# A change to a kernel

A Trainium2 kernel in raw Bass. Each change is traced through the code before it is run; then its result is given, and at the end why.

## The inputs

From the reference program:

~~~python
kernel_name = 'mk_rec_standalone_d1_rec_r8_6c65bb'
~~~

The reference program's inputs, by name, type and shape:

~~~text
r_dense_x: float32 [512, 13]
r_cat_idx: int32 [512, 26]
L0_rec_emb_table: float32 [26, 12500, 128]
L0_rec_Wd1: float32 [13, 512]
L0_rec_bd1: float32 [512]
L0_rec_Wd2: float32 [512, 256]
L0_rec_bd2: float32 [256]
L0_rec_Wdf: float32 [256, 128]
L0_rec_bdf: float32 [128]
L0_rec_Wt1: float32 [479, 1024]
L0_rec_bt1: float32 [1024]
L0_rec_Wt2: float32 [1024, 1024]
L0_rec_bt2: float32 [1024]
L0_rec_Wt3: float32 [1024, 512]
L0_rec_bt3: float32 [512]
L0_rec_Wt4: float32 [512, 256]
L0_rec_bt4: float32 [256]
L0_rec_Wo: float32 [256, 1]
L0_rec_bo: float32 [1]
~~~

## The kernel

This version passes the check below.

~~~python
import concourse.bass as bass
from concourse import mybir
from contextlib import ExitStack
F32 = mybir.dt.float32
F32R = mybir.dt.float32r
I32 = mybir.dt.int32
U32 = mybir.dt.uint32
ALU = mybir.AluOpType
ACT = mybir.ActivationFunctionType
P = 128
N_CAT, N_CONT, E, VOCAB = 26, 13, 128, 12500
BATCH = 512
TILES = BATCH // P
BOT = [N_CONT, 512, 256, E]
NZ = N_CAT + 1
HALF = NZ // 2
PAIRS = NZ * HALF
PAIR_CHUNKS = 3
IC = NZ // PAIR_CHUNKS
PC = IC * HALF
TOP = [PAIRS + E, 1024, 1024, 512, 256]
M1, M2, M3 = (n // P for n in TOP[1:4])
HALF2 = TOP[2] // 2
Q = 4
GROUPS = P // Q
NZE = NZ + NZ % 2
GRAM_M = 32 * (Q - 1) + NZE
ROUND = 4
ROUNDS = GROUPS // ROUND
ZG = 4
Z_GROUPS = [(f, min(ZG, N_CAT - f)) for f in range(0, N_CAT, ZG)]
NG = len(Z_GROUPS)
FEATURE_SLOTS = (1, 17)
GRAM_SLOTS = (20, 6 * M1 - 2)
SPLIT_LOADS = M1 + M2 // 2
COLS = {}
_at = 0
for _name, _n in (("bd1", 4), ("bd2", 2), ("bdf", 1), ("bt1", M1), ("bt2", M2), ("bt3", M3), ("bo", 1)):
    COLS[_name] = _at
    _at += _n
N_SMALL = _at
def at_least(engine, sem, n):
    if n > 0:
        engine.wait_ge(sem, n)
def build(nc, x_t, cat_idx, emb, small, rows4, wd1, wd2, wdf, wt1, wt2, wt3, wt4, out):
    ctx = ExitStack()
    with ctx:
        def sb(name, shape, dt=F32, where=ctx):
            return where.enter_context(nc.sbuf_tensor(name, shape, dt))
        def pb(name, shape, dt=F32):
            return ctx.enter_context(nc.psum_tensor(name, shape, dt))
        def sem(name):
            return ctx.enter_context(nc.semaphore(name))
        w1 = sb("w1", [P, PAIR_CHUNKS, TOP[1]])
        w2h = sb("w2h", [P, M1, TOP[2]], F32R)
        w3h = sb("w3h", [P, M2, TOP[3]], F32R)
        with ExitStack() as whole:
            w2 = sb("w2", [P, M1, TOP[2]], where=whole)
            w3 = sb("w3", [P, M2, TOP[3]], where=whole)
        w2l = sb("w2l", [P, M1, TOP[2]], F32R)
        w3l = sb("w3l", [P, M2, TOP[3]], F32R)
        w4 = sb("w4", [P, M3, TOP[4]])
        sm = sb("sm", [P, N_SMALL])
        b4_wo = sb("b4_wo", [P, 2, TOP[4]])
        rows = sb("rows", [P, N_CAT, E])
        zt = sb("zt", [P, GROUPS, 2, Q, 32], F32R)
        s_ij = sb("s_ij", [P, NZ, GROUPS])
        raw = sb("raw", [P, 2, HALF2])
        xt = sb("xt", [P, PAIR_CHUNKS, P])
        dense_t = sb("dense_t", [P, BATCH])
        pre = sb("pre", [P, M1, BATCH])
        ident = sb("ident", [P, P])
        row_of = sb("row_of", [P, TILES, N_CAT], I32)
        act = sb("act", [P, 4, P])
        a3 = sb("a3", [P, M3, P])
        logits = sb("logits", [P, TILES])
        probs = sb("probs", [P, TILES])
        table_warm = sb("table_warm", [P, 1])
        with ExitStack() as start:
            with ExitStack() as first:
                wdf_sb = sb("wdf_sb", [P, 2, BOT[3]], where=first)
                idx = sb("idx", [P, TILES, N_CAT], I32, where=first)
                idx_clip = sb("idx_clip", [P, TILES, N_CAT], I32, where=first)
                idx_neg = sb("idx_neg", [P, TILES, N_CAT], I32, where=first)
                base = sb("base", [P, TILES, N_CAT], I32, where=first)
            xb = sb("xb", [P, NZ + HALF, 32], where=start)
            xw = sb("xw", [P, HALF, 2, HALF], where=start)
            xp = sb("xp", [P, NZ, HALF], where=start)
            sb("gap", [P, 2 * M1 * P - 32 * (NZ + HALF) - 2 * HALF * HALF - PAIRS], where=start)
            w1d = sb("w1d", [P, TOP[1]], where=start)
            wd2_sb = sb("wd2_sb", [P, 4, BOT[2]], where=start)
        a1h = sb("a1h", [P, M1, P], F32R)
        a1l = sb("a1l", [P, M1, P], F32R)
        a2h = sb("a2h", [P, M2, P], F32R)
        a2l = sb("a2l", [P, M2, P], F32R)
        xc = act[:].rearrange("p a b -> p (a b)")[0:N_CONT, :]
        wd1_sb = a3[:].rearrange("p a b -> p (a b)")[0:N_CONT, :]
        h1 = pre[:, 0:4, :]
        h2 = pre[:, 4:6, :]
        z4 = s_ij[:].rearrange("p j g -> p (j g)")[:, 0:2 * TOP[4]].rearrange("p (h n) -> p h n", h=2)
        tp = pb("tp", [P, 2, 512])
        gp = pb("gp", [P, 4, 512])
        mp = pb("mp", [P, 2, 512])
        idx_in = sem("idx_in")
        bottom_in = sem("bottom_in")
        small_in = sem("small_in")
        wd2_in = sem("wd2_in")
        w1d_in = sem("w1d_in")
        w1_in = [sem(f"w1_in{c}") for c in range(PAIR_CHUNKS)]
        w4_in = sem("w4_in")
        rows4_in = sem("rows4_in")
        w_in = [sem(f"w_in{n}") for n in range(SPLIT_LOADS)]
        base_made = sem("base_made")
        ident_made = sem("ident_made")
        zeroed = sem("zeroed")
        idx_step = sem("idx_step")
        gathered = [sem(f"gathered{g}") for g in range(NG)]
        bot_ready = sem("bot_ready")
        bot_out = sem("bot_out")
        pre_ready = sem("pre_ready")
        pre_out = sem("pre_out")
        w_hi = sem("w_hi")
        w_lo = sem("w_lo")
        ft_ready = sem("ft_ready")
        zt_hi = sem("zt_hi")
        zt_lo = sem("zt_lo")
        gram_ready = sem("gram_ready")
        ex_half = sem("ex_half")
        ex_done = sem("ex_done")
        xb_ready = sem("xb_ready")
        xw_ready = sem("xw_ready")
        xp_ready = sem("xp_ready")
        pairs_ready = sem("pairs_ready")
        xt_ready = sem("xt_ready")
        l1_ready = sem("l1_ready")
        l1_out = sem("l1_out")
        a1_hi = sem("a1_hi")
        a2_hi = sem("a2_hi")
        a_lo = sem("a_lo")
        l2_ready = sem("l2_ready")
        l3_ready = sem("l3_ready")
        raw_ready = sem("raw_ready")
        turned = sem("turned")
        relu_act = sem("relu_act")
        relu_dve = sem("relu_dve")
        a3_ready = sem("a3_ready")
        l4_ready = sem("l4_ready")
        z4_ready = sem("z4_ready")
        logits_ready = sem("logits_ready")
        probs_ready = sem("probs_ready")
        out_done = sem("out_done")
        def bias(name, m):
            return sm[:, COLS[name] + m:COLS[name] + m + 1]
        def l1_bank(m):
            return gp[:, m % 5, 0:P] if m % 5 < 4 else mp[:, 0, 0:P]
        def gram_banks(t, r):
            return gp[:, 2 * (r % 2):2 * (r % 2) + 2, :] if t else tp[:, 0:2, :] if r % 3 == 2 else gp[:, 2 * (r % 3):2 * (r % 3) + 2, :]
        def blocks(a, t, r, q):
            n = 2 * Q * NZE
            pairs = gram_banks(t, r)[32 * q:32 * q + NZ, :, 0:2 * n].rearrange("p k (g c) -> p k g c", g=2)
            return pairs[:, :, :, NZE * (Q * a + q):NZE * (Q * a + q) + NZ]
        def sums(r, q):
            return s_ij[32 * q:32 * q + NZ, :, ROUND * r:ROUND * (r + 1)].rearrange("p j (k g) -> p k g j", k=2)
        def zt_features(part, g):
            f0, nf = Z_GROUPS[g]
            return zt[:, :, part, :, f0:f0 + nf].rearrange("p g q f -> p f q g")
        def transposed(g):
            nf = Z_GROUPS[g][1]
            return gp[:, g % 4, 0:nf * P].rearrange("p (f q g) -> p f q g", f=nf, q=Q)
        def zt_dense(part):
            return zt[:, :, part, :, N_CAT].rearrange("p g q -> p q g")
        def dense(t):
            return dense_t[:, t * P:(t + 1) * P].rearrange("p (q g) -> p q g", q=Q)
        def split_weights(n):
            if n < M1:
                return [w[:, n, :] for w in (w2, w2h, w2l)]
            k = 2 * (n - M1)
            return [w[:, k:k + 2, :].rearrange("p k n -> p (k n)") for w in (w3, w3h, w3l)]
        block = ctx.enter_context(nc.Block())
        @block.sync
        def _(sp):
            sp.dma_start(idx[:], cat_idx.rearrange("(t p) c -> p t c", p=P)).then_inc(idx_in, 16)
            sp.dma_start(wd1_sb[:], wd1).then_inc(bottom_in, 16)
            sp.dma_start(xc[:], x_t).then_inc(bottom_in, 16)
            sp.dma_start(sm[:], small).then_inc(small_in, 16)
            sp.dma_start(wd2_sb[:], wd2.rearrange("(k p) n -> p k n", p=P)).then_inc(wd2_in, 16)
            sp.dma_start(wdf_sb[:], wdf.rearrange("(k p) n -> p k n", p=P)).then_inc(wd2_in, 16)
            def load_to_split(n):
                dst = split_weights(n)[0]
                if n < M1:
                    src = wt2[n * P:(n + 1) * P, :]
                else:
                    k = 2 * (n - M1)
                    src = wt3[k * P:(k + 2) * P, :].rearrange("(k p) n -> p k n", p=P)
                    dst = dst.rearrange("p (k n) -> p k n", k=2)
                sp.dma_start(dst, src).then_inc(w_in[n], 16)
            load_to_split(0)
            sp.dma_start(w1d[:], wt1[PAIRS:PAIRS + E, :]).then_inc(w1d_in, 16)
            for n in range(1, M1):
                if n >= 3:
                    sp.wait_ge(w_in[n - 2], 16)
                load_to_split(n)
            for c in range(PAIR_CHUNKS):
                if c < 2:
                    sp.wait_ge(w_in[M1 - 2 + c], 16)
                else:
                    sp.wait_ge(w1_in[0], 16)
                sp.dma_start(w1[0:PC, c, :], wt1[c * PC:(c + 1) * PC, :]).then_inc(w1_in[c], 16)
            sp.wait_ge(gathered[NG - 1], 16 * Z_GROUPS[NG - 1][1])
            for n in range(M1, SPLIT_LOADS):
                load_to_split(n)
            sp.dma_start(w4[:], wt4.rearrange("(k p) n -> p k n", p=P)).then_inc(w4_in, 16)
            sp.dma_start(b4_wo[:].rearrange("p a n -> p (a n)"),
                         bass.AP(tensor=rows4.tensor, offset=rows4.offset, ap=[[0, P], [1, 2 * TOP[4]]])).then_inc(rows4_in, 16)
            for t in range(TILES):
                sp.wait_ge(probs_ready, t + 1)
                sp.dma_start(out[t * P:(t + 1) * P, :], probs[:, t:t + 1]).then_inc(out_done, 16)
            sp.wait_ge(out_done, 16 * TILES)
        @block.gpsimd
        def _(pool):
            pool.iota(base[:], pattern=[[0, TILES], [VOCAB, N_CAT]], base=0, channel_multiplier=0).then_inc(base_made, 1)
            pool.memset(ident[:], 0.0).then_inc(ident_made, 1)
            pool.wait_ge(ident_made, 1)
            pool.affine_select(out=ident[:], in_=ident[:], compare_op=ALU.not_equal, fill=1.0, base=0,
                               pattern=[[-1, P]], channel_multiplier=1).then_inc(ident_made, 1)
            pool.wait_ge(idx_step, 4)
            for t in range(TILES):
                for g, (f0, nf) in enumerate(Z_GROUPS):
                    if t >= 1:
                        pool.wait_ge(ft_ready, NG * (t - 1) + g + 1)
                    for f in range(f0, f0 + nf):
                        pool.indirect_dma_start(
                            out=rows[:, f, :], out_offset=None, in_=emb.rearrange("c v e -> (c v) e"),
                            in_offset=bass.IndirectOffsetOnAxis(ap=row_of[:, t, f:f + 1].bitcast(U32), axis=0),
                        ).then_inc(gathered[g], 16)
        @block.tensor
        def _(pe):
            def bottom():
                pe.wait_ge(bottom_in, 32)
                n = 0
                for m in range(4):
                    at_least(pe, bot_out, n - 1)
                    pe.matmul(mp[:, n % 2, :], wd1_sb[:, m * P:(m + 1) * P], xc[:], start=True, stop=True).then_inc(bot_ready, 1)
                    n += 1
                pe.wait_ge(wd2_in, 32)
                for m in range(2):
                    at_least(pe, bot_out, n - 1)
                    for k in range(4):
                        if m == 0:
                            pe.wait_ge(bot_out, k + 1)
                        last = pe.matmul(mp[:, n % 2, :], wd2_sb[:, k, m * P:(m + 1) * P], h1[:, k, :], start=(k == 0), stop=(k == 3))
                    last.then_inc(bot_ready, 1)
                    n += 1
                for k in range(2):
                    pe.wait_ge(bot_out, 4 + k + 1)
                    last = pe.matmul(mp[:, n % 2, :], wdf_sb[:, k, :], h2[:, k, :], start=(k == 0), stop=(k == 1))
                last.then_inc(bot_ready, 1)
            def dense_products(m):
                if m == 0:
                    pe.wait_ge(bot_out, 7)
                elif m >= 2:
                    pe.wait_ge(pre_out, m - 1)
                pe.matmul(mp[:, (m + 1) % 2, :], w1d[:, m * P:(m + 1) * P], dense_t[:], start=True, stop=True).then_inc(pre_ready, 1)
            def transpose_feature(t, f):
                g, n = f // ZG, f % ZG
                if n == 0:
                    pe.wait_ge(gathered[g], 16 * Z_GROUPS[g][1] * (t + 1))
                    if g >= 4:
                        pe.wait_ge(zt_lo, (1 + NG) * t + 1 + g - 3)
                    elif t >= 1:
                        pe.wait_ge(l1_out, M1 * (t - 1) + min(6 + g, M1))
                feature = pe.transpose(gp[:, g % 4, n * P:(n + 1) * P], rows[:, f, :], ident[:])
                if n == Z_GROUPS[g][1] - 1:
                    feature.then_inc(ft_ready, 1)
            def gram(t, g):
                r, k = g // ROUND, g % ROUND
                if g == 0:
                    pe.wait_ge(zt_lo, (1 + NG) * (t + 1))
                before = r - (2 if t else 3)
                if k == 0 and before >= 0:
                    pe.wait_ge(ex_done, ROUNDS * t + before + 1)
                n = 2 * Q * NZE
                last = pe.matmul(gram_banks(t, r)[0:GRAM_M, k // 2, n * (k % 2):n * (k % 2 + 1)],
                                 zt[:, g, 0, :, :].rearrange("p q f -> p (q f)")[:, 0:GRAM_M], zt[:, g, :, :, 0:NZE], start=True, stop=True)
                if k == ROUND - 1:
                    last.then_inc(gram_ready, 1)
            def transpose_pairs(t):
                pe.wait_ge(xp_ready, 2 * (t + 1))
                at_least(pe, relu_act, 4 * t)
                for c in range(PAIR_CHUNKS):
                    src = xp[:, IC * c:IC * (c + 1), :].rearrange("p i d -> p (i d)")
                    last = pe.transpose(tp[0:PC, 0, c * P:(c + 1) * P], src, ident[:])
                last.then_inc(pairs_ready, 1)
            def layer_1(t, m):
                if m == 0:
                    pe.wait_ge(xt_ready, t + 1)
                if m == 4 and t == 0:
                    pe.wait_ge(pre_out, M1)
                if m >= 5:
                    pe.wait_ge(l1_out, M1 * t + m - 4)
                for k in range(PAIR_CHUNKS):
                    last = pe.matmul(l1_bank(m), w1[0:PC, k, m * P:(m + 1) * P], xt[0:PC, k, :], start=(k == 0), stop=(k == PAIR_CHUNKS - 1))
                last.then_inc(l1_ready, 1)
            def product(o, ah, al, wh, wl, k, n, cols, between, lo=0):
                pe.matmul(o, ah[:, k, :], wh[:, k, cols], start=(k == 0), stop=False)
                between()
                pe.matmul(o, ah[:, k, :], wl[:, k, cols], start=False, stop=False)
                between()
                if lo > 0:
                    pe.wait_ge(a_lo, lo)
                last = pe.matmul(o, al[:, k, :], wh[:, k, cols], start=False, stop=(k == n - 1))
                if k < n - 1:
                    between()
                return last
            def turn(t, h):
                pe.wait_ge(raw_ready, 3 * t + h + 1)
                if h == 1:
                    pe.wait_ge(relu_act, 4 * t + 2)
                    pe.wait_ge(relu_dve, 4 * t + 2)
                for c in range(4):
                    o = tp[:, c // 2, (c % 2) * P:(c % 2 + 1) * P] if h < 2 else tp[:, 1, c * P:(c + 1) * P]
                    last = pe.transpose(o, raw[:, h % 2, c * P:(c + 1) * P], ident[:])
                last.then_inc(turned, 1)
            def layer_2(t):
                slot = [0]
                def next_steps():
                    for step, steps, (first, last) in ((transpose_feature, N_CAT, FEATURE_SLOTS), (gram, GROUPS, GRAM_SLOTS)):
                        n, slots = slot[0] - first, last - first
                        if 0 <= n < slots and t + 1 < TILES:
                            for s in range(n * steps // slots, (n + 1) * steps // slots):
                                step(t + 1, s)
                    slot[0] += 1
                if t == 0:
                    pe.wait_ge(w_lo, M1)
                for h in range(2):
                    if h == 0:
                        pe.wait_ge(l1_out, M1 * t + 5)
                    else:
                        at_least(pe, z4_ready, t)
                    for k in range(M1):
                        lo = 0
                        if h == 0 and k % 2 == 0:
                            pe.wait_ge(a1_hi, 4 * t + k // 2 + 1)
                            lo = 8 * t + k // 2 + 1
                        if h == 1 and k == 4:
                            turn(t, 0)
                        last = product(mp[:, h, :], a1h, a1l, w2h, w2l, k, M1, slice(h * HALF2, (h + 1) * HALF2), next_steps, lo)
                    last.then_inc(l2_ready, 1)
            def layer_3(t):
                if t == 0:
                    pe.wait_ge(w_lo, SPLIT_LOADS)
                for k in range(M2):
                    if k == 2:
                        turn(t, 1)
                    if k == 6 and t + 1 < TILES:
                        transpose_pairs(t + 1)
                    lo = 0
                    if k % 2 == 0:
                        pe.wait_ge(a2_hi, 4 * t + k // 2 + 1)
                        lo = 8 * t + 4 + k // 2 + 1
                    last = product(mp[:, 0, :], a2h, a2l, w3h, w3l, k, M2, slice(0, TOP[3]), lambda: None, lo)
                last.then_inc(l3_ready, 1)
            def layer_4(t):
                if t == 0:
                    pe.wait_ge(w4_in, 16)
                for k in range(M3):
                    pe.wait_ge(a3_ready, M3 * t + k + 1)
                    last = pe.matmul(mp[:, 1, 0:TOP[4]], a3[:, k, :], w4[:, k, :], start=(k == 0), stop=(k == M3 - 1))
                last.then_inc(l4_ready, 1)
            bottom()
            pe.wait_ge(ident_made, 2)
            pe.wait_ge(w1d_in, 16)
            for f in range(4 * ZG):
                transpose_feature(0, f)
            for m in range(4):
                dense_products(m)
            for g in range(4, NG):
                for f in range(g * ZG, g * ZG + Z_GROUPS[g][1]):
                    transpose_feature(0, f)
                if g < 6:
                    dense_products(g)
            for g in range(GROUPS):
                gram(0, g)
            for m in range(6, M1):
                dense_products(m)
            transpose_pairs(0)
            for c in range(PAIR_CHUNKS):
                pe.wait_ge(w1_in[c], 16)
            for t in range(TILES):
                for m in range(M1):
                    if t >= 1 and m == 2:
                        turn(t - 1, 2)
                    if t >= 1 and m == 5:
                        layer_4(t - 1)
                    layer_1(t, m)
                layer_2(t)
                layer_3(t)
            turn(TILES - 1, 2)
            layer_4(TILES - 1)
        @block.scalar
        def _(sc):
            def split_hi(n):
                weights, high, _ = split_weights(n)
                sc.wait_ge(w_in[n], 16)
                sc.copy(high, weights).then_inc(w_hi, 1)
            def bottom_out(n):
                name, m, dst = (("bd1", n, h1[:, n, :]) if n < 4 else ("bd2", n - 4, h2[:, n - 4, :]) if n < 6 else ("bdf", 0, dense_t[:]))
                sc.wait_ge(bot_ready, n + 1)
                sc.activation(dst, mp[:, n % 2, :], ACT.Relu, bias=bias(name, m)).then_inc(bot_out, 1)
            def dense_products_out(m):
                sc.wait_ge(pre_ready, m + 1)
                sc.activation(pre[:, m, :], mp[:, (m + 1) % 2, :], ACT.Identity, bias=bias("bt1", m)).then_inc(pre_out, 1)
            def dense_feature(t):
                sc.wait_ge(bot_out, 7)
                at_least(sc, gram_ready, ROUNDS * t)
                sc.copy(zt_dense(0), dense(t)).then_inc(zt_hi, 1)
            def features(t, g):
                sc.wait_ge(ft_ready, NG * t + g + 1)
                sc.copy(zt_features(0, g), transposed(g)).then_inc(zt_hi, 1)
            def gram(t, r):
                if r == 0:
                    at_least(sc, xb_ready, 2 * t)
                    at_least(sc, logits_ready, t - 1)
                sc.wait_ge(gram_ready, ROUNDS * t + r + 1)
                for q in range(Q):
                    sc.activation(sums(r, q), blocks(0, t, r, q), ACT.Copy, scale=0.5).then_inc(ex_half, 1)
            def wrap_columns(t):
                sc.wait_ge(xb_ready, 2 * t + 1)
                sc.copy(xw[:, :, 0, :], xb[:, NZ - HALF:NZ, NZ - HALF:NZ])
                sc.copy(xw[:, :, 1, :], xb[:, NZ - HALF:NZ, 0:HALF]).then_inc(xw_ready, 1)
            def relu_half(t, h):
                sc.wait_ge(turned, 3 * t + h + 1)
                sc.wait_ge(a_lo, 8 * t + 4 + 2 * h)
                for c in range(2):
                    sc.activation(act[:, c, :], tp[:, 0, c * P:(c + 1) * P], ACT.Relu, bias=bias("bt2", 4 * h + c)).then_inc(relu_act, 1)
            def half_2_hi(t, h, n):
                k = 4 * h + 2 * n
                sc.wait_ge((relu_act, relu_dve)[n], 4 * t + 2 * h + 2)
                sc.copy(a2h[:, k:k + 2, :], act[:, 2 * n:2 * n + 2, :]).then_inc(a2_hi, 1)
            def copy_sums(t, h, bank, ready, n):
                sc.wait_ge(ready, n)
                sc.copy(raw[:, h % 2, :], mp[:, bank, :]).then_inc(raw_ready, 1)
            def relu_3(t):
                sc.wait_ge(turned, 3 * t + 3)
                for c in range(M3):
                    sc.activation(a3[:, c, :], tp[:, 1, c * P:(c + 1) * P], ACT.Relu, bias=bias("bt3", c)).then_inc(a3_ready, 1)
            def sigmoid(t):
                sc.wait_ge(logits_ready, t + 1)
                sc.activation(probs[:, t:t + 1], logits[:, t:t + 1], ACT.Sigmoid, bias=bias("bo", 0)).then_inc(probs_ready, 1)
            sc.wait_ge(ident_made, 2)
            sc.activation(table_warm[:], ident[:, 0:1], ACT.Sigmoid)
            sc.wait_ge(small_in, 16)
            for n in range(4):
                bottom_out(n)
            split_hi(0)
            split_hi(1)
            bottom_out(4)
            split_hi(2)
            split_hi(3)
            bottom_out(5)
            split_hi(4)
            bottom_out(6)
            dense_feature(0)
            for g in range(4):
                features(0, g)
            split_hi(5)
            for m in range(4):
                dense_products_out(m)
                if m % 2:
                    split_hi(6 + m // 2)
            for g in range(4, NG):
                features(0, g)
                if g < 6:
                    dense_products_out(g)
            sc.wait_ge(zeroed, 1)
            for r in range(ROUNDS):
                gram(0, r)
            dense_products_out(6)
            wrap_columns(0)
            dense_products_out(7)
            for t in range(TILES):
                more = t + 1 < TILES
                for n in range(M1 // 2):
                    sc.wait_ge(l1_out, M1 * t + 2 * n + 2)
                    sc.activation(a1h[:, 2 * n:2 * n + 2, :], act[:, 2 * (n % 2):2 * (n % 2) + 2, :], ACT.Relu).then_inc(a1_hi, 1)
                    if t >= 1 and n == 0:
                        relu_3(t - 1)
                if more:
                    dense_feature(t + 1)
                if t >= 1:
                    sigmoid(t - 1)
                if more:
                    for g in range(NG):
                        features(t + 1, g)
                        if t == 0 and g < SPLIT_LOADS - M1:
                            split_hi(M1 + g)
                for r in range(ROUNDS):
                    if r == 1:
                        copy_sums(t, 0, 0, l2_ready, 2 * t + 1)
                    if r == 5:
                        relu_half(t, 0)
                    if r >= 6:
                        half_2_hi(t, 0, r - 6)
                    if more:
                        gram(t + 1, r)
                copy_sums(t, 1, 1, l2_ready, 2 * t + 2)
                relu_half(t, 1)
                half_2_hi(t, 1, 0)
                half_2_hi(t, 1, 1)
                if more:
                    wrap_columns(t + 1)
                copy_sums(t, 2, 0, l3_ready, t + 1)
            relu_3(TILES - 1)
            sigmoid(TILES - 1)
        @block.vector
        def _(ve):
            ve.wait_ge(idx_in, 16)
            ve.tensor_scalar(idx_clip[:], idx[:], float(-VOCAB), float(VOCAB - 1), ALU.max, ALU.min).then_inc(idx_step, 1)
            ve.wait_ge(idx_step, 1)
            ve.tensor_scalar(idx_neg[:], idx_clip[:], 0.0, float(VOCAB), ALU.is_lt, ALU.mult).then_inc(idx_step, 1)
            ve.wait_ge(idx_step, 2)
            ve.tensor_tensor(idx[:], idx_clip[:], idx_neg[:], ALU.add).then_inc(idx_step, 1)
            ve.wait_ge(idx_step, 3)
            ve.wait_ge(base_made, 1)
            ve.tensor_tensor(row_of[:], idx[:], base[:], ALU.add).then_inc(idx_step, 1)
            ve.memset(s_ij[:], 0.0).then_inc(zeroed, 1)
            ve.memset(zt[:, :, :, :, NZ:32].bitcast(F32), 0.0).then_inc(zeroed, 1)
            def split_lo(n):
                weights, high, low = split_weights(n)
                ve.wait_ge(w_hi, n + 1)
                ve.tensor_tensor(low, weights, high.bitcast(F32), ALU.subtract).then_inc(w_lo, 1)
            def dense_feature(t):
                ve.wait_ge(zt_hi, (1 + NG) * t + 1)
                ve.tensor_tensor(zt_dense(1), dense(t), zt_dense(0).bitcast(F32), ALU.subtract).then_inc(zt_lo, 1)
            def features(t, g):
                ve.wait_ge(zt_hi, (1 + NG) * t + g + 2)
                ve.tensor_tensor(zt_features(1, g), transposed(g), zt_features(0, g).bitcast(F32), ALU.subtract).then_inc(zt_lo, 1)
            def gram(t, r):
                ve.wait_ge(gram_ready, ROUNDS * t + r + 1)
                for q in range(Q):
                    ve.wait_ge(ex_half, Q * (ROUNDS * t + r) + q + 1)
                    last = ve.tensor_tensor(sums(r, q), sums(r, q), blocks(1, t, r, q), ALU.add)
                last.then_inc(ex_done, 1)
            def turn_rows(t):
                at_least(ve, l2_ready, 2 * t)
                ve.wait_ge(ex_done, ROUNDS * (t + 1))
                ve.transpose(xb[:, 0:NZ, :].rearrange("p j i -> p (j i)"), s_ij[:].rearrange("p j g -> p (j g)")).then_inc(xb_ready, 1)
            def gather_pairs(t):
                ve.transpose(xb[:, NZ:NZ + HALF, :].rearrange("p j i -> p (j i)"), s_ij[:, 0:HALF, :].rearrange("p j g -> p (j g)")).then_inc(xb_ready, 1)
                ve.wait_ge(xb_ready, 2 * (t + 1))
                def diagonals(x, at, n, row, step):
                    flat = x[:].rearrange("p a b -> p (a b)") if x is xb else x[:].rearrange("p a b c -> p (a b c)")
                    return bass.AP(tensor=flat.tensor, offset=flat.offset + at, ap=[list(flat.ap[0]), [row, n], [step, HALF]])
                n = NZ - HALF
                ve.tensor_tensor(xp[:, 0:n, :], diagonals(xb, 32, n, 33, 32), diagonals(xb, 1, n, 33, 1), ALU.add).then_inc(xp_ready, 1)
                ve.wait_ge(xw_ready, t + 1)
                ve.tensor_tensor(xp[:, n:NZ, :], diagonals(xb, 33 * n + 32, HALF, 33, 32), diagonals(xw, 1, HALF, 2 * HALF + 1, 1), ALU.add).then_inc(xp_ready, 1)
            def pairs_out(t):
                ve.wait_ge(pairs_ready, t + 1)
                ve.tensor_copy(xt[0:PC, :, :], tp[0:PC, 0, 0:PAIR_CHUNKS * P].rearrange("p (c b) -> p c b", c=PAIR_CHUNKS)).then_inc(xt_ready, 1)
            def layer_1_out(t, m):
                ve.wait_ge(l1_ready, M1 * t + m + 1)
                at_least(ve, a_lo, 8 * t + m // 2 - 1)
                ve.tensor_tensor(act[:, m % 4, :], l1_bank(m), pre[:, m, t * P:(t + 1) * P], ALU.add).then_inc(l1_out, 1)
            def layer_1_lo(t, n):
                ve.wait_ge(a1_hi, 4 * t + n + 1)
                ve.scalar_tensor_tensor(out=a1l[:, 2 * n:2 * n + 2, :], in0=act[:, 2 * (n % 2):2 * (n % 2) + 2, :], scalar=0.0,
                                        in1=a1h[:, 2 * n:2 * n + 2, :].bitcast(F32), op0=ALU.max, op1=ALU.subtract).then_inc(a_lo, 1)
            def relu_half(t, h):
                ve.wait_ge(turned, 3 * t + h + 1)
                ve.wait_ge(a_lo, 8 * t + 4 + 2 * h)
                for c in range(2):
                    ve.tensor_scalar(act[:, 2 + c, :], tp[:, 1, c * P:(c + 1) * P], bias("bt2", 4 * h + 2 + c), 0.0,
                                     ALU.add, ALU.max).then_inc(relu_dve, 1)
            def half_2_lo(t, h, n):
                k = 4 * h + 2 * n
                ve.wait_ge(a2_hi, 4 * t + 2 * h + n + 1)
                ve.tensor_tensor(a2l[:, k:k + 2, :], act[:, 2 * n:2 * n + 2, :], a2h[:, k:k + 2, :].bitcast(F32), ALU.subtract).then_inc(a_lo, 1)
            def last_layers(t):
                ve.wait_ge(l4_ready, t + 1)
                ve.tensor_tensor(z4[:, 0, :], mp[:, 1, 0:TOP[4]], b4_wo[:, 0, :], ALU.add).then_inc(z4_ready, 1)
                ve.wait_ge(z4_ready, t + 1)
                ve.scalar_tensor_tensor(out=z4[:, 1, :], in0=z4[:, 0, :], scalar=0.0, in1=b4_wo[:, 1, :], op0=ALU.max,
                                        op1=ALU.mult, accum_out=logits[:, t:t + 1]).then_inc(logits_ready, 1)
            for n in range(5):
                split_lo(n)
            dense_feature(0)
            for g in range(4):
                features(0, g)
            for n in range(5, M1):
                split_lo(n)
            for g in range(4, NG):
                features(0, g)
            for r in range(ROUNDS):
                gram(0, r)
            turn_rows(0)
            gather_pairs(0)
            ve.wait_ge(rows4_in, 16)
            for t in range(TILES):
                more = t + 1 < TILES
                pairs_out(t)
                layer_1_out(t, 0)
                layer_1_out(t, 1)
                for n in range(M1 // 2):
                    if n < M1 // 2 - 1:
                        layer_1_out(t, 2 * n + 2)
                        layer_1_out(t, 2 * n + 3)
                    layer_1_lo(t, n)
                    if t >= 1 and n == 1:
                        last_layers(t - 1)
                if more:
                    dense_feature(t + 1)
                    for g in range(NG):
                        features(t + 1, g)
                        if t == 0 and g < SPLIT_LOADS - M1:
                            split_lo(M1 + g)
                for r in range(ROUNDS):
                    if r == 5:
                        relu_half(t, 0)
                    if more:
                        gram(t + 1, r)
                    if r >= 6:
                        half_2_lo(t, 0, r - 6)
                if more:
                    turn_rows(t + 1)
                relu_half(t, 1)
                half_2_lo(t, 1, 0)
                half_2_lo(t, 1, 1)
                if more:
                    gather_pairs(t + 1)
            last_layers(TILES - 1)
def pair_rows():
    rows = []
    for i in range(NZ):
        for d in range(1, HALF + 1):
            lo, hi = sorted((i, (i + d) % NZ))
            rows.append(lo * (2 * NZ - lo - 1) // 2 + hi - lo - 1)
    return rows
def kernel(**inputs):
    import numpy as np
    import concourse.bacc as bacc
    from concourse.bass_utils import run_bass_kernel_spmd as run
    a = {k.replace("L0_rec_", ""): np.asarray(v) for k, v in inputs.items()}
    small = np.concatenate([np.broadcast_to(a[n], (P, 1)) if n == "bo" else a[n].reshape(-1, P).T for n in COLS], axis=1)
    order = pair_rows() + list(range(PAIRS, PAIRS + E))
    laid_out = {
        "x_t": a["r_dense_x"].T, "cat_idx": a["r_cat_idx"], "emb": a["emb_table"], "small": small,
        "rows4": np.concatenate([a["bt4"].reshape(1, -1), a["Wo"].reshape(1, -1)], axis=1), "wd1": a["Wd1"], "wd2": a["Wd2"], "wdf": a["Wdf"],
        "wt1": a["Wt1"][order], "wt2": a["Wt2"], "wt3": a["Wt3"], "wt4": a["Wt4"],
    }
    nc = bacc.Bacc("TRN2", target_bir_lowering=False, num_devices=1)
    arrays, args = {}, []
    for name, x in laid_out.items():
        x = np.ascontiguousarray(x)
        arrays[f"in_{name}"] = x
        args.append(nc.dram_tensor(f"in_{name}", x.shape, mybir.dt.from_np(x.dtype), kind="ExternalInput").ap())
    args.append(nc.dram_tensor("out_0", (BATCH, 1), F32, kind="ExternalOutput").ap())
    build(nc, *args)
    r = run(nc, [arrays], core_ids=[0])
    return r.results[0]["out_0"]
~~~

## The check

Each version is built for the chip and then run in the instruction-level simulator with its race detector on. The run must end, and the outputs must be finite and agree with the reference within bounds. A version can fail by a data race, a semaphore race, a deadlock, NaN or inf, wrong values, a read of memory that it has not written, or a refusal by the build. The simulator fills memory that was never written with NaN and refuses most reads of bytes that still belong to an earlier tile. The race detector takes semaphore waits and drains, with what follows from them, as order. Queue order serves between TensorE's matmuls and transposes, except in the row-tile case below; on another engine it does not order a compute instruction's write after an earlier compute instruction's read, whatever the distance. It also counts as data races, when nothing orders them, two engines on one PSUM bank and 32-partition quadrant, reads included; two matmuls from different row tiles of one tiling mode into one bank and quadrant; and two Pool instructions in which different Q7 cores both read or both write the same 16 partitions, the cores being counted from each operand's start partition. A wait on an engine's compute instruction covers its earlier compute instructions. Most reads of SBUF or PSUM bytes last written under another tensor's name are refused, padding included.

## Change 1, to the kernel above

~~~diff
--- before.py
+++ after.py
@@ -31,7 +31,7 @@
 Z_GROUPS = [(f, min(ZG, N_CAT - f)) for f in range(0, N_CAT, ZG)]
 NG = len(Z_GROUPS)
 FEATURE_SLOTS = (1, 17)
-GRAM_SLOTS = (20, 6 * M1 - 2)
+GRAM_SLOTS = (24, 6 * M1 - 1)
 SPLIT_LOADS = M1 + M2 // 2
 COLS = {}
 _at = 0
~~~

### Trace

1. The diff has one hunk with one altered line: `GRAM_SLOTS = (20, 6 * M1 - 2)` becomes `(24, 6 * M1 - 1)`. `TOP[1]` is 1024, so M1 = 8 and the pair goes from (20, 46) to (24, 47). Only `next_steps` inside `layer_2` uses it. It decides when `gram(t + 1, s)` is issued for s = 0..31, which touches gp banks 0-3, `zt`, and the semaphores `zt_lo`, `ex_done` and `gram_ready`.

2. How often is `next_steps` called? In `product`, `between()` runs after the first matmul, after the second, and after the third under `if k < n - 1:`. With n = M1 = 8, one h gives 7 × 3 + 2 = 23 calls. Two values of h give 46. `slot[0]` starts at 0 and is raised after each call, so the calls see slots 0 to 45.

3. Old window: `n = slot - 20` and `slots = 26`. Slot 45 gives n = 25, and `range(25*32//26, 26*32//26)` is range(30, 32). All 32 groups are issued, so the count of 46 agrees with the old constant.

4. New window: slots = 47 - 24 = 23. Slot 24 gives n = 0, `range(0, 1)`: step 0. Slot 34 gives n = 10, `range(13, 15)`: steps 13 and 14. Slot 45 gives n = 21, `range(29, 30)`: 21*32//23 = 672//23 = 29 and 704//23 = 30, so step 29 only. Steps 30 and 31 belong to n = 22, which needs slot 46. No call sees slot 46.

5. Are groups 30 and 31 issued elsewhere? The only other caller is `for g in range(GROUPS): gram(0, g)`, which is for t = 0. `slot` is local to one `layer_2` call, so nothing is carried over. For tile 1 they are never issued.

6. What hangs on them? `gram` increments only under `if k == ROUND - 1:`, thus at g = 3, 7, ..., 31. Tile 0 brings `gram_ready` to 8. Tile 1 issues groups 0 to 29, so increments come at g = 3, ..., 27: seven, reaching 15. ScalarE's `gram(1, 7)` does `sc.wait_ge(gram_ready, ROUNDS * t + r + 1)`, which is 16.

7. Could a later increment supply the sixteenth? The next `gram` calls are for tile 2, in `layer_2(1)`. TensorE must first finish `layer_3(0)`. At k = 2 that calls `turn(0, 1)`, which waits `raw_ready` for 2. That second increment comes from ScalarE's `copy_sums(t, 1, 1, l2_ready, 2 * t + 2)`, which is after the loop over r, and thus behind `gram(1, 7)`. So TensorE waits for ScalarE's copy and ScalarE waits for TensorE's group: a cycle. VectorE also stops, in its own `gram(1, 7)` at `gram_ready` 16.

8. Does the later start stop anything sooner? `turn(0, 0)` falls at h = 1, k = 4, after slots 0 to 34, by which steps 0 to 14 are due. It needs `raw_ready` 1, from `copy_sums(0, 0)` at r = 1, after ScalarE's `gram(1, 0)`. Group 3 has already incremented `gram_ready` to 9, and `l2_ready` is 1 after h = 0. Step 8 needs `ex_done` 9 (round 0) and step 12 needs 10 (round 1), both reachable, since ScalarE's round 1 lies just after that copy. Steps 20 and later need round 3 and come after the turn; step 28 needs round 5, behind `relu_half(0, 0)`, whose `turned` count is by then supplied. No earlier block appears.

9. Does the shift open a race before the stop? `gram(1, 0)` still waits `zt_lo` for 14, so every feature of tile 1 has been read out of gp before it is overwritten. Each reuse of a bank pair keeps its `ex_done` wait. Both `turn(0, 0)` and the layer 2 products use tp and mp, not gp, so the moved matmuls meet no new neighbour in their banks. These waits close the moved accesses, and no increments were given to another semaphore.

10. Is the cycle certain? It comes from counts alone: 15 increments against a wait for 16, with the next producer behind `turn(0, 1)`. No schedule alters it. The values of tile 1 would also lack groups 30 and 31, but no output of that tile is reached. The forecast is a hang during tile 0's layer 3, with ScalarE at `gram_ready` 16 and TensorE at `raw_ready` 2.

Verdict before the run: it deadlocks (chance of passing: 2 in 100).

### Result

The version deadlocked.

~~~text
DeadlockException: Deadlock detected!
simulate(): machine quiescent with 10 timeline(s) still parked — deadlock:
  Core 0: ACT waits for PE, PE waits for ACT.
  Core 0: ACT is stuck at I-1574 (Activation, kernel.py:426): gram_ready (Sem142) is 15 and must be >= 16. PE I-900 (Matmult, kernel.py:283) would add 1, but comes 125 instructions after I-742, where PE is stuck; 13 more instructions would add to it.
  Core 0: PE is stuck at I-742 (EventSemaphore, just before kernel.py:322): raw_ready (Sem157) is 1 and must be >= 2. ACT I-1579 (TensorCopy, kernel.py:442) would add 1, but comes 4 instructions after I-1574, where ACT is stuck; 10 more instructions would add to it.
  Core 0: DVE is stuck at I-2084 (EventSemaphore, just before kernel.py:542): gram_ready (Sem142) is 15 and must be >= 16. PE I-900 (Matmult, kernel.py:283) would add 1, but comes 125 instructions after I-742, where PE is stuck; 13 more instructions would add to it.
  Core 0: PL is stuck at I-353 (RegisterMove, just before kernel.py:232): ft_ready (Sem139) is 14 and must be >= 15. PE I-830 (Matmult, kernel.py:272) would add 1, but comes 69 instructions after I-742, where PE is stuck; 13 mo
~~~

## Trying a fix

Steps 4 to 7 found this: slots end at 45, but `6 * M1 - 1` leaves groups 30 and 31 for slot 46. ACT and DVE need `gram_ready` 16 and find 15; PE needs `raw_ready` 2 and finds 1. Only the end bound needs restoring; the later start can stay.

~~~diff
--- before.py
+++ after.py
@@ -32,5 +32,5 @@
 NG = len(Z_GROUPS)
 FEATURE_SLOTS = (1, 17)
-GRAM_SLOTS = (24, 6 * M1 - 1)
+GRAM_SLOTS = (24, 6 * M1 - 2)
 SPLIT_LOADS = M1 + M2 // 2
 COLS = {}
~~~

With 46 - 24 = 22 slots, slot 45 gives `range(30, 32)`, so all 32 groups are issued and `gram_ready` reaches 16. By slot 34, just before `turn(t, 0)`, groups 0 to 15 are due, fewer than the 18 of the passing window, and need only rounds 0 and 1 cleared. The denser tail keeps its `ex_done` waits, and rounds 5 and later follow that turn. No buffer, space or semaphore total changes, so the risk of a hidden fault is small. Chance of passing: 96 in 100.

The patched version passed the check.

The pass confirms that all 32 groups fit in 22 slots and that the counts now meet; the patched version was not run on a chip. The patch cures the fault: the missing matmuls are issued and no order is added. It keeps the later start, 24, and gives up the later end, which no call could reach. `FEATURE_SLOTS` ends well before slot 45 and needs no mending.

## Why change 1 failed

The last group must be issued by the last call of `next_steps` or before it, because `gram` increments only `if k == ROUND - 1:` and the tile's eighth increment is on that group. The rule comes from the code's own counts. Before the change the window's end equalled the number of calls, 46, so the last slot used closed the range.

A chip would likely hang too (not run): the Trainium skill's page on debugging hangs lists unsatisfiable semaphore waits as a cause.

The trace in hindsight. The forecast of a hang was right, and steps 4 to 7 decided it.

Step 9 is false in "still waits `zt_lo` for 14". The code has `pe.wait_ge(zt_lo, (1 + NG) * (t + 1))` with NG = 7, which for t = 1 is 16. The protection it claims holds with that value: 16 covers the dense feature and all seven feature groups of both tiles. The patched version leaves that wait as it was and passed.

To carry over. When a change moves the end of a slot window that hands out work, count the calls that advance the slot and check that the final item is issued by the last of them or earlier, since a semaphore increment may hang on that item alone.
